# A change to a kernel

A Trainium2 kernel in raw Bass. Each change is traced through the code before it is run; then its result is given, and at the end why.

## The inputs

From the reference program:

~~~python
kernel_name = 'mk_flamingo_gated_d2_seqx_r2_d05e49'
~~~

The reference program's inputs, by name, type and shape:

~~~text
x: float32 [2, 2048, 512]
ctx_1024: float32 [2, 77, 512]
mask_BxS2_bf0: bool [2, 77]
g_xattn: float32 [2]
g_ffn: float32 [2]
L0_xattn_W: float32 [512, 512]
L0_xattn_b: float32 [512]
L0_ffn_w_up: float32 [2048, 512]
L0_ffn_w_down: float32 [512, 2048]
L1_xattn_Wq: float32 [512, 512]
L1_xattn_bq: float32 [512]
L1_xattn_Wkv: float32 [512, 1024]
L1_xattn_bkv: float32 [1024]
L1_xattn_Wout: float32 [512, 512]
L1_xattn_bout: float32 [512]
L1_ffn_gate_w: float32 [2048, 512]
L1_ffn_up_w: float32 [2048, 512]
L1_ffn_down_w: float32 [512, 2048]
L1_ffn_s_in: float32 [1]
L1_ffn_s_in_down: float32 [1]
~~~

## The kernel

This version passes the check below. Parts that the changes do not touch are left out, as marked.

~~~python
import numpy as np
import concourse.bass as bass
from concourse import mybir
from contextlib import ExitStack
F32, F16, BF16, F8 = mybir.dt.float32, mybir.dt.float16, mybir.dt.bfloat16, mybir.dt.float8e4
U8, U16, U32 = mybir.dt.uint8, mybir.dt.uint16, mybir.dt.uint32
ALU = mybir.AluOpType
ACT = mybir.ActivationFunctionType
AX = mybir.AxisListType
P = 128
B, S, D = 2, 2048, 512
M = 77
F = 2048
KD = D // P
KF = F // P
TILES = 4
T = TILES * P
GROUPS = B * S // T
HEADS, HD = 16, 32
HC = P // HD
NC = HEADS // HC
# ... lines 22 to 27 left out
FP4_PIECES = [(n, i) for n in range(3) for i in range(PIECES)]
QUANT_PARTS = 5
# ... lines 30 to 44 stand in the diff
TANH_UNITS = 4
# ... lines 46 to 59 left out
SLOT_Q = TILE_AT[-1] + 4
# ... lines 61 to 68 left out
PREP_SLOTS = SLOT_STATS1
# ... lines 70 to 82 stand in the diff
            return ctx.enter_context(nc.sbuf_tensor(name, shape, dt))
        w_up = sb("w_up", [P, KD, F], F8)
# ... lines 85 to 87 left out
        w_down = sb("w_down", [P, KF, D], BF16)
        w_q = [sb(f"w_q{i}", [P, KD, D], F16) for i in range(2)]
# ... lines 90 to 97 stand in the diff
        mrow = sb("mrow", [P, B, HC, M], BF16)
        borow = sb("borow", [P, D], F16)
        ident = sb("ident", [P, P], F32)
        ones = sb("ones", [P, 1], F32)
        powers = sb("powers", [P, 2, TILES], F32)
        def cols(name, n):
            return sb(name, [P, n], F32)
# ... lines 105 to 115 left out
        x3 = sb("x3", [P, TILES, D], F32)
        xt = [sb(f"xt{i}", [P, KD, T], F16) for i in range(2)]
        region = sb("region", [P, 2 * KF * T], F16)
        half = KF * T
        def f16_at(at, *dims):
            return region[:, at:at + dims[0] * dims[1]].rearrange("p (a b) -> p a b", a=dims[0])
        hn = [f16_at(i * 2 * F, 2, F) for i in range(2)]
        ht = [f16_at(half + i * 2 * F, 2, F).rearrange("p a (f t) -> p a f t", f=KF) for i in range(2)]
        stage_w = region[:, :].bitcast(F32)
# ... lines 125 to 145 stand in the diff
        stats = sb("stats", [P, 2, TILES, 6], F32)
        mv = sb("mv", [P, 2, TILES, 2], F32)
        ve, rstd = sb("ve", [P, 2, TILES], F32), sb("rstd", [P, 2, TILES], F32)
        rn, nm1, rs1, rr1 = (cols(n, TILES) for n in ("rn", "nm1", "rs1", "rr1"))
# ... lines 150 to 157 stand in the diff
        spare = pair[:, :, :].rearrange("p r f -> p (r f)").bitcast(F32)
        xqt = sb("xqt", [P, TILES, KD, P], BF16)
        hqt = sb("hqt", [P, KF, P], BF16)
        th = sb("th", [P, 2, D], F32)
# ... lines 162 to 179 left out
        spare_w = spare.rearrange("p (k d) -> p k d", k=KD)
# ... lines 181 to 194 stand in the diff
        sm = {n: ctx.enter_context(nc.semaphore("p_" + n)) for n in names}
        sg = {n: ctx.enter_context(nc.semaphore("g_" + n)) for n in per}
        def tile_at(n, lag):
            t, c = divmod(n - lag, NC)
            return t if c == NC - 1 and 0 <= t < TILES else None
# ... lines 200 to 206 stand in the diff
            eng.wait_ge(sg[name], g * per[name] + (per[name] if k is None else k) + ahead.get(name, 0))
        x_g_ap = x.rearrange("b (g t p) d -> g b p t d", t=TILES // B, p=P)
# ... lines 209 to 211 left out
        def _(sp):
            def load(dst, src, name):
                sp.dma_start(dst, src).then_inc(sm[name], 16)
# ... lines 215 to 233 left out
            sp.sem_inc(sg["stored"], ahead["stored"])
            load(wkv_s, chunks(wkv, KD), "loaded_kv")
            load(x3[0:M, 0:2, :], ctx_n, "loaded_kv")
# ... lines 237 to 242 stand in the diff
                load(stage_dn[i].rearrange("p (k d) -> p k d", k=KF // 2),
                     chunks(w_dn_t, KF)[:, i * KF // 2:(i + 1) * KF // 2, :], "loaded_dn")
            sp.wait_ge(sm["ctx_psum"], 3)
            load(stage_w.rearrange("p (k f) -> p k f", k=KD), chunks(w_up_t, KD), "loaded_up")
            load_x(0)
            sp.wait_ge(sm["split"], 1)
            for m, (n, i) in enumerate(FP4_PIECES):
                if m < 2:
                    sp.wait_ge(sm["ctx_done"], 2)
# ... lines 252 to 257 stand in the diff
                if n == 2:
                    sp.dma_start_transpose(w_down[:, :, i * P:(i + 1) * P], hq[:, :]).then_inc(sm["wt_done"], 16)
                else:
                    for t in range(TILES):
                        c = TILES * i + t
                        sp.dma_start_transpose((w_gate, w_gup)[n][:, :, c * P:(c + 1) * P],
                                               hq[:, t * D:(t + 1) * D]).then_inc(sm["wt_done"], 16)
# ... lines 265 to 271 left out
            for m, (n, i) in enumerate(FP4_PIECES):
                if m < 2:
                    sp.wait_ge(sm["wmax_part"], len(FP4_PIECES) - 1 + m)
                else:
                    sp.wait_ge(sm["piece_read"], m - 1)
# ... lines 277 to 279 left out
                if m in HT_AFTER:
# ... lines 281 to 286 stand in the diff
                    want(sp, "xqt", g, 16)
                sp.dma_start_transpose(xqt[:, 2 * h:2 * h + 2].rearrange("p t k c -> p (t k) c"),
                                       hq[:, 2 * h * D:2 * (h + 1) * D]).then_inc(sg["xqt"], 16)
# ... lines 290 to 299 left out
            def turns(g, g1):
# ... lines 301 to 306 left out
                if g1 is not None:
                    turn_ht(g1, 2)
                    turn_ht(g1, 3)
# ... lines 310 to 315 stand in the diff
                        turn_last(g, a)
            for g in range(GROUPS):
# ... lines 318 to 320 left out
        def _(pool):
# ... lines 322 to 329 left out
            eng.tensor_tensor(w_o[1][:, :, :], spare_w, w_o[0][:, :, :], ALU.subtract).then_inc(sm["wout_lo"], 1)
# ... lines 331 to 337 left out
            def root(stage, g):
                want(pool, f"var{stage}", g)
                eng.tensor_tensor(rstd[:, 0, :], ve[:, 0, :], powers[:, 0, :], ALU.pow).then_inc(sg[f"rstd{stage}"], 1)
            def root1(g, a):
                want(pool, "var1", g, a + 1)
                ts = slice(2 * a, 2 * a + 2)
                eng.tensor_tensor(rstd[:, 0, ts], ve[:, 0, ts], powers[:, 0, ts], ALU.pow).then_inc(sg["rstd1"], 1)
            def root4(g, a):
# ... lines 346 to 369 stand in the diff
                        ts = slice(2 * a, 2 * a + 2)
                        eng.tensor_tensor(rms[:, ts], ms[:, ts], powers[:, 1, ts], ALU.pow).then_inc(sg["rms"], 1)
# ... lines 372 to 386 left out
        def _(act):
# ... lines 388 to 405 left out
            def stage1(g, n):
                if (u := tile1_at(n, 1)) is not None:
                    x_hi(1, g, u)
                if (u := tile1_at(n, 3)) is not None:
                    want(act, "nm1", g, u + 1)
                    eng.activation(p1[:, u % 2, :], bank[u % 2][:, 0:M], ACT.Exp, bias=nm1[:, u:u + 1],
                                   accum_out=rs1[:, u:u + 1]).then_inc(sg["ex1"], 1)
                if (u := tile1_at(n, 4)) is not None:
                    want(act, "p1t", g, u + 1)
                    eng.activation(pt1[0][:, u % 2, :], bank[u % 2][0:M, P:2 * P], ACT.Copy).then_inc(sg["p1h"], 1)
# ... lines 416 to 418 left out
            def up(g, s):
                t, n = divmod(s, CHUNKS)
# ... lines 421 to 426 stand in the diff
                eng.activation(hn[0][:, t % 2, n * D:(n + 1) * D], bank[s % 2][:, :], ACT.Gelu).then_inc(sg["hh"], 1)
                want(act, "g32", g, s + 1)
                eng.activation(sq[:, :], g32[:, s % 2, :], ACT.Square,
                               accum_out=ssq[:, t, n:n + 1]).then_inc(sg["sq"], 1)
            def tanh4(g, u):
# ... lines 432 to 434 left out
                eng.activation(th[:, u % 2, :], bank[4][:, :], ACT.Tanh, scale=half_cg[:, :]).then_inc(sg["th"], 1)
            def silu4(g, u):
# ... lines 437 to 439 left out
                eng.activation(th[:, u % 2, :], bank[4][:, :], ACT.Silu, scale=cg[:, :]).then_inc(sg["th"], 1)
            def query(g, c):
# ... lines 442 to 472 stand in the diff
                        want(act, "out3", g, t)
                    eng.activation(ot[0], bank[3][:, :].rearrange("p (k t) -> p k t", k=KD),
                                   ACT.Copy).then_inc(sg["oth"], 1)
# ... lines 476 to 492 left out
            def phase_b(g, s4):
                for s in range(SLOTS):
# ... lines 495 to 500 left out
                    for t in T3_AT.get(s, ()):
# ... lines 502 to 511 stand in the diff
                phase_a(g, g + 1)
# ... lines 513 to 520 left out
        def _(dve):
            eng = nc.vector
            steps = [0]
            def done(ins):
                steps[0] += 1
                ins.then_inc(sm["dve_step"], 1)
            def settle():
                dve.wait_ge(sm["dve_step"], steps[0])
            def split(hi, lo, src):
# ... lines 530 to 539 stand in the diff
            for i in range(2):
                done(eng.tensor_copy(b0_two[:, :, i], b0[:, :]))
            dve.wait_ge(sm["ctx_psum"], 1)
# ... lines 543 to 548 left out
            for c in range(KD):
                src = bank[2 + c // 2][:, 256 * (c % 2):256 * (c % 2) + B * M].rearrange("p (b m) -> p b m", b=B)
# ... lines 551 to 555 left out
            done(eng.tensor_copy(crow[0:1], hi2[0:1]))
            dve.wait_ge(sm["loaded_q"], 16)
# ... lines 558 to 564 stand in the diff
                settle()
                split(vals0[0][:, b, :], vals0[1][:, b, :], sq[0:M, :])
# ... lines 567 to 570 left out
            for h in range(HC):
                done(eng.tensor_scalar(mrow[0:1, :, h, :], mask_b, -3e38, 10.0, ALU.mult, ALU.mult))
# ... lines 573 to 596 stand in the diff
                dve.wait_ge(sm[name], 16 * len(stages))
                dve.wait_ge(sm["wsum_all"], n)
# ... lines 599 to 799 left out
            def prepare(m, q):
# ... lines 801 to 807 left out
                if q == QUANT_PARTS - 1 and m:
# ... lines 809 to 845 stand in the diff
                        want(dve, "stored", g - 1)
                    eng.scalar_tensor_tensor(x3[:, t, :], bank[3][:, :], tg[:, 1:2], xb[:, t, :],
                                             ALU.mult, ALU.add).then_inc(sg["x3"], 1)
# ... lines 849 to 866 left out
            def phase_b(g, s4):
                if s4 is not None:
                    norm_stats(4, s4, (2, 3))
                for s in range(SLOTS):
# ... lines 871 to 889 left out
                    if SLOT_Q < s <= SLOT_Q + NC:
                        c = s - SLOT_Q - 1
                        want(dve, "qh", g, c + 1)
                        eng.tensor_tensor(qt[1][:, c, :], q32[:, c % 2, :], qt[0][:, c, :],
# ... lines 894 to 902 stand in the diff
                        for m, q in PREP_AT.get(s, []):
# ... lines 904 to 1002 left out
        def _(pe):
            mm, tr = nc.tensor.matmul, nc.tensor.transpose
            def product(out, pairs):
                for n, (lhs, rhs) in enumerate(pairs):
                    last = mm(out, lhs, rhs, start=(n == 0), stop=(n == len(pairs) - 1))
                return last
            pe.wait_ge(sm["loaded_w0t"], 2 * 16)
            for c in range(KD):
                cs = slice(c * P, (c + 1) * P)
                last = product(bank[6 + c // 2][:, 256 * (c % 2):256 * (c % 2) + B * M],
                               [(w0t_s[:, k, cs], ct[:, k, :]) for k in range(KD)])
            last.then_inc(sm["ctx_psum"], 1)
            pe.wait_ge(sm["loaded_w0"], 16)
            pe.wait_ge(sm["ctx_done"], 1)
            for c in range(KD):
                product(bank[2 + c // 2][:, 256 * (c % 2):256 * (c % 2) + B * M],
# ... lines 1019 to 1025 stand in the diff
            for b in range(B):
                last = product(bank[4 + b][0:M, :],
                               [(ct[:, k, b * M:(b + 1) * M], wkv_s[:, k, D:2 * D]) for k in range(KD)])
            last.then_inc(sm["ctx_psum"], 1)
# ... lines 1030 to 1039 stand in the diff
                elif stage == 3:
                    want(pe, "hh", g)
                for k in range(KD):
                    last = tr(state_bank(stage, t)[:, k * P:(k + 1) * P], xn[:, t, k * P:(k + 1) * P], ident[:, :])
                last.then_inc(sg[f"tr{stage}"], 1)
            def stage1(g, n):
# ... lines 1046 to 1054 left out
                if (u := tile1_at(n, 3)) is not None:
                    want(pe, "ex1", g, u + 1)
                    tr(bank[u % 2][0:M, P:2 * P], p1[:, u % 2, :], ident[:, :]).then_inc(sg["p1t"], 1)
                if (u := tile1_at(n, 5)) is not None:
                    b = u // 2
                    want(pe, "p1l", g, u + 1)
                    product(bank[u % 2][:, :], [(pt1[0][:, u % 2, :], vals0[0][:, b, :]),
                                                (pt1[0][:, u % 2, :], vals0[1][:, b, :]),
# ... lines 1063 to 1071 stand in the diff
                t, n = divmod(s, CHUNKS)
# ... lines 1073 to 1079 stand in the diff
                        want(pe, "xl2", g, t + 1)
                ts = slice(t * P, (t + 1) * P)
                for h in halves:
                    for k in range(h * KD // 2, (h + 1) * KD // 2):
                        for i in range(2):
                            last = mm(bank[s % 2][:, :], xt[i][:, k, ts], w_up[:, k, n * D:(n + 1) * D],
# ... lines 1086 to 1101 left out
            def gate_up(g, u):
                t, n = divmod(u, 4)
                ns = slice(n * D, (n + 1) * D)
                for i, (w, read) in enumerate(((w_gate, "hg"), (w_gup, "hid"))):
# ... lines 1106 to 1109 left out
                            want(pe, read, g, u)
# ... lines 1111 to 1123 stand in the diff
                if q == 0:
                    want(pe, "qh", g + 1)
                    want(pe, "hqt", g)
                for k in range(4 * q, 4 * q + 4):
                    last = mm(bank[3][:, :], hqt[:, k, :], w_down[:, k, :], start=(k == 0), stop=(k == KF - 1))
                if q == 3:
                    last.then_inc(sg["dn4"], 1)
            def query(g, c):
# ... lines 1132 to 1135 left out
                cs = slice(c * P, (c + 1) * P)
                product(bank[2 + c % 2][:, :],
                        [pr for k in range(KD) for pr in ((w_q[0][:, k, cs], xt[0][:, k, :]),
                                                          (w_q[0][:, k, cs], xt[1][:, k, :]),
                                                          (w_q[1][:, k, cs], xt[0][:, k, :]))]).then_inc(sg["qp"], 1)
# ... lines 1141 to 1185 stand in the diff
                        want(pe, "x3", g, t)
                    elif g:
                        want(pe, "out4", g - 1)
# ... lines 1189 to 1195 stand in the diff
                            [pr for k in range(KD) for pr in ((ot[0][:, k, :], w_o[0][:, k, :]),
                                                              (ot[0][:, k, :], w_o[1][:, k, :]),
                                                              (ot[1][:, k, :], w_o[0][:, k, :]))]
                            + [(row_one[:, :], borow[:, :])]).then_inc(sg["out3"], 1)
# ... lines 1200 to 1207 left out
            def phase_b(g, s4):
                for s in range(SLOTS):
# ... lines 1210 to 1213 left out
                    for kind, k, halves in FILL_AT.get(s, ()):
                        if kind == "up":
                            up(g, k, halves)
                        else:
# ... lines 1218 to 1226 stand in the diff
                        query(g, s - SLOT_Q)
                    if s4 is not None and s in DOWN4_LAST:
# ... lines 1229 to 1234 stand in the diff
                phase_a(g, g + 1)
# ... lines 1236 to 1249 left out
def kernel(x, ctx_1024, mask_BxS2_bf0, g_xattn, g_ffn, L0_xattn_W, L0_xattn_b, L0_ffn_w_up, L0_ffn_w_down,
# ... lines 1251 to 1254 left out
    def rows(a, n):
# ... lines 1256 to 1258 left out
    ctx_1024 = np.asarray(ctx_1024)
# ... lines 1260 to 1266 stand in the diff
        w_up_t=np.asarray(L0_ffn_w_up).T, w_dn_t=np.asarray(L0_ffn_w_down).T,
        wq=L1_xattn_Wq, bq_c=by_chunk(np.asarray(L1_xattn_bq)),
# ... lines 1269 to 1275 stand in the diff
        ins[f"in_{name}"] = a
# ... lines 1277 to 1280 left out
~~~

## The check

Each version is built for the chip and then run in the instruction-level simulator with its race detector on. The run must end, and the outputs must be finite and agree with the reference within bounds. A version can fail by a data race, a semaphore race, a deadlock, NaN or inf, wrong values, a read of memory that it has not written, or a refusal by the build. The simulator fills memory that was never written with NaN and refuses most reads of bytes that still belong to an earlier tile.

## Change 1, to the kernel above

~~~diff
--- before.py
+++ after.py
@@ -30,15 +30,21 @@
 START1 = (0, 1, 6, 7)
 STATS1_AT = {2: (2,), 3: (3,)}
 NORM1_AT = 5
-LATE_QUANT, LATE_DOWN, LATE_OUT = 2, (4, 5, 6, 7), 8
+LATE_QUANT, LATE_DOWN, LATE_OUT = 0, (3, 4, 5, 6), 7
 VAR2_AT = START1[-1] + 7
 NORM2_AT = VAR2_AT + 2
 T2_AT = NORM2_AT + 1
 UPS_A = 8
-UP_AT = {T2_AT + 1 + i: i for i in range(UPS_A)}
-VAR4_AT = TILES * NC + 1
-X4_STEPS = {VAR4_AT + 2: (0, 1), VAR4_AT + 3: (2,), VAR4_AT + 4: (3,), VAR4_AT + 5: (4,)}
-STEPS = max(TILES * NC + 10, T2_AT + 1 + UPS_A)
+UP_AT = {T2_AT + 2 + i: i for i in range(UPS_A)}
+LAG_MX, LAG_S = 1, 5
+LAG_V = LAG_S + 2
+LAG_ON, LAG_OT, LAG_OTL, LAG_OUT, LAG_X3 = (LAG_V + i for i in (1, 2, 3, 4, 5))
+VAR4_AT = NC + NC - 1 + LAG_X3 + 1
+X4_STEPS = {VAR4_AT + 1: (0, 1), VAR4_AT + 2: (2,), VAR4_AT + 3: (3,), VAR4_AT + 4: (4,)}
+STEPS = TILES * NC + LAG_X3
+HE = HD + 1
+OA, OB_AT = 12, HC * M
+MXR = 48
 CHUNKS = F // D
 UP_SLOTS = TILES * CHUNKS
 TILE_AT = (1, 6, 11, 16)
@@ -70,13 +76,12 @@
 PREPS = [(m, q) for m in range(len(FP4_PIECES)) for q in range(2, QUANT_PARTS)]
 PREP_AT = {s: PREPS[len(PREPS) * s // PREP_SLOTS:len(PREPS) * (s + 1) // PREP_SLOTS] for s in range(PREP_SLOTS)}
 POOL_MS = {UPS_A + 5: 0, UP_SLOTS: 1}
-ROOT4_AFTER = UPS_A - 2
 HT_AFTER = {3: 0, 4: 1, 6: 2, 8: 3}
 WT_AT = [16 * (TILES * min(m, 2 * PIECES) + max(m - 2 * PIECES, 0)) for m in range(len(FP4_PIECES) + 1)]
 WT_DONE = WT_AT[-1]
 RADD = bass.bass_isa.ReduceOp.add
 RMAX = bass.bass_isa.ReduceOp.max
-def build(nc, x, ctx_t, ctx_n, mask, gates, s_in_r, w0, w0_t, b0_c, w_up_t, w_dn_t, wq, bq_c, wkv, bk_c,
+def build(nc, x, ctx_t, ctx_n, mask, gates, s_in_r, w0, w0_t, b0_c, w_up_t, w_dn_t, wq, bq_c, wkv, bk_c, mask_t,
           bv_r, wout, bout_r, gate_w, up_w, down_w, out):
     with ExitStack() as ctx:
         def sb(name, shape, dt):
@@ -90,8 +95,12 @@
         w_o = [sb(f"w_o{i}", [P, KD, D], F16) for i in range(2)]
         keys0 = [sb(f"keys0{i}", [P, KD, B, M], F16) for i in range(2)]
         vals0 = [sb(f"vals0{i}", [M, B, D], F16) for i in range(2)]
-        keys1 = [sb(f"keys1{i}", [P, B, NC, HC, M], F16) for i in range(2)]
-        vals1 = [sb(f"vals1{i}", [M, B, D], F16) for i in range(2)]
+        kst = sb("kst", [3 * HD, HEADS, B * M], F16)
+        vals1 = sb("vals1", [M, B, HEADS, HE], F16)
+        vals1_lo = sb("vals1_lo", [M, B, D], F16)
+        sel = sb("sel", [P, HEADS], BF16)
+        mx = sb("mx", [P, 2, P], BF16)
+        mask_u8, mcol = sb("mask_u8", [M, B], U8), sb("mcol", [M, B], F32)
         row_one = sb("row_one", [P, P], F16)
         crow = sb("crow", [P, B, M], F16)
         row_one_b = sb("row_one_b", [P, P], BF16)
@@ -125,21 +134,20 @@
         stage_dn = [w[:, :, :].rearrange("p k f -> p (k f)").bitcast(F32) for w in (w_gate, w_gup)]
         def f32_at(at, n):
             return region[:, at:at + 2 * n].bitcast(F32)
-        qt = [region[:, i * KD * T:(i + 1) * KD * T].rearrange("p (c t) -> p c t", c=NC) for i in range(2)]
-        q32 = f32_at(2 * KD * T, 2 * T).rearrange("p (r t) -> p r t", r=2)
-        at = 2 * KD * T + 4 * T
-        pt3 = [region[:, at + i * 2 * HC * P:at + (i + 1) * 2 * HC * P].rearrange("p (r h t) -> p r h t", r=2, h=HC)
+        qt = [region[:, i * 2 * F:i * 2 * F + F].rearrange("p (c t) -> p c t", c=NC) for i in range(2)]
+        p32 = f32_at(F, 2 * HC * P).rearrange("p (r n) -> p r n", r=2)
+        pt3 = [region[:, 3 * F + i * 2 * HC * P:3 * F + (i + 1) * 2 * HC * P].rearrange("p (r n) -> p r n", r=2)
                for i in range(2)]
         xn = f32_at(half, TILES * D).rearrange("p (t d) -> p t d", t=TILES)
-        at = half + 2 * TILES * D
-        p3 = f32_at(at, 2 * HC * M).rearrange("p (r h m) -> p r h m", r=2, h=HC)
-        at += 4 * HC * M
+        on3 = f32_at(2 * half - 4 * D, D)
         ot = [region[:, 2 * half - (2 - i) * D:2 * half - (1 - i) * D].rearrange("p (k t) -> p k t", k=KD)
               for i in range(2)]
-        assert at <= 2 * half - 2 * D
+        qs = sb("qs", [3 * HD, HEADS, T], F16)
         g32 = sb("g32", [P, 2, T], F32)
-        sq, acc = sb("sq", [P, T], F32), sb("acc", [P, T], F32)
-        on3 = acc[:, :]
+        q32 = g32
+        k_stage = [g32[:, :, :].rearrange("p a d -> p (a d)").bitcast(F16)[:, i * NC * B * M:(i + 1) * NC * B * M]
+                   .rearrange("p (c n) -> p c n", c=NC) for i in range(2)]
+        sq = sb("sq", [P, T], F32)
         p1 = sq[:, 0:2 * M].rearrange("p (t m) -> p t m", t=2)
         pt1 = [sq[0:M, 2 * M + i * P:2 * M + (i + 1) * P].bitcast(F16).rearrange("p (r t) -> p r t", r=2)
                for i in range(2)]
@@ -150,8 +158,8 @@
         ms, rms, rr2 = (cols(n, TILES) for n in ("ms", "rms", "rr2"))
         ssq = sb("ssq", [P, TILES, CHUNKS], F32)
         ve2, sdev = sb("ve2", [P, 2, TILES], F32), sb("sdev", [P, 2, TILES], F32)
-        nm3 = sb("nm3", [P, 2, HC], F32)
-        rs3, rr3 = sb("rs3", [P, 2, HEADS], F32), cols("rr3", HEADS)
+        nm3 = sb("nm3", [P, 2, MXR], F32)
+        rr3 = cols("rr3", HEADS)
         hid = sb("hid", [P, F], F32)
         pair = sb("pair", [P, 2, F], F16)
         code_all, hq = pair[:, 0, :], pair[:, 1, :].bitcast(BF16)
@@ -181,14 +189,14 @@
         hid_w = hid[:, :].rearrange("p (k d) -> p k d", k=KD)
         bank = [ctx.enter_context(nc.psum_tensor(f"bank{i}", [P, D], F32)) for i in range(8)]
         names = ("pool_step pool_const dve_step loaded_small loaded_w0 loaded_w0t loaded_b0 loaded_kv loaded_q "
-                 "loaded_o loaded_up loaded_dn loaded_piece0 loaded_piece1 split wout_hi wout_lo ctx_psum ctx_done tern_part tern_done wsum_all "
+                 "loaded_o loaded_up loaded_dn loaded_piece0 loaded_piece1 split wout_hi wout_lo ctx_psum ctx_done stacked_k tern_part tern_done wsum_all "
                  "wmax_part wmax_all piece_read piece_codes wt_done last_turn0 last_turn1 tanh_done").split()
         per = dict(xin=32, var1=2, var2=1, var3=1, var4=2, rstd1=2, rstd2=1, rstd3=1, rstd4=2,
                    xn1=4, xn2=4, xn3=4, tr1=4, tr2=4, tr3=4, xh1=4, xh2=4, xh3=4, xl1=4, xl2=4, xl3=4,
                    sc1=4, nm1=4, ex1=4, p1t=4, p1h=4, p1l=4, o1=4, x1=4,
                    up=16, g32=16, hh=16, hl=16, sq=16, ms=2, rms=2, ht_even=64, ht_odd=64, dn=4, x2=4,
-                   qp=4, q32=4, qh=4, ql=4, sc3=16, nm3=16, p3=16, p3t=16, p3h=16,
-                   p3l=16, o3=16, on3=4, ott=4, oth=4, otl=4, out3=4, x3=4,
+                   qp=4, q32=4, qh=4, ql=4, stacked0=192, stacked1=192, sc3=16, nm3=16, nmc=4, nmt=4, mh=4, ml=4,
+                   s3=16, p3=16, p3l=16, o3=16, on3=4, ott=4, oth=4, otl=4, out3=4, x3=4,
                    xq=2, xqt=32, gu=16, th=16, gate=16, hg=TANH_UNITS, hid=16, hq=4, hqt=64, dn4=4,
                    out4=4, stored=32)
         ahead = dict(stored=per["stored"])
@@ -200,7 +208,9 @@
         def tile1_at(n, lag):
             return START1.index(n - lag) if n - lag in START1 else None
         def state_bank(stage, t):
-            return bank[t % 2 + (4 if stage == 2 and t >= 2 else 0)]
+            return bank[t % 2]
+        def o_parts(t):
+            return ((0, OA, bank[2][:, 0:OA * HE]), (OA, HEADS, bank[4 + t % 2][:, OB_AT:OB_AT + (HEADS - OA) * HE]))
         def want_ht(eng, g, t):
             want(eng, ("ht_even", "ht_odd")[t % 2], g, 32 * (t // 2 + 1))
         def want(eng, name, g, k=None):
@@ -237,6 +247,7 @@
             load(x3[0:M, 2, :], bv_r, "loaded_kv")
             load(x3[0:2, 3, :], bout_r, "loaded_kv")
             load(mask_b, mask, "loaded_kv")
+            load(mask_u8[:, :], mask_t, "loaded_kv")
             load(hid_w, chunks(wq, KD), "loaded_q")
             load(spare.rearrange("p (k d) -> p k d", k=KD), chunks(wout, KD), "loaded_o")
             for i in range(2):
@@ -252,6 +263,11 @@
                 else:
                     sp.wait_ge(sm["wmax_part"], m - 1)
                 load_piece(piece_in[m % 2], n, i, m)
+                if m == 1:
+                    for r in range(3):
+                        for j in range(HC):
+                            sp.dma_start(kst[HD * r:HD * (r + 1), :, :].rearrange("p (c j) n -> p c j n", j=HC)[:, :, j, :],
+                                         k_stage[r % 2][HD * j:HD * (j + 1)]).then_inc(sm["stacked_k"], 16)
             def turn(m):
                 n, i = FP4_PIECES[m]
                 sp.wait_ge(sm["piece_codes"], m + 1)
@@ -281,6 +297,17 @@
                     turn_ht(0, HT_AFTER[m])
             for m in (-2, -1):
                 turn(len(FP4_PIECES) + m)
+            def stack_q(g):
+                want_ht(sp, g, 2)
+                want_ht(sp, g, 3)
+                for a in range(2):
+                    cs = slice(2 * a, 2 * a + 2)
+                    for r, made, i in ((0, "qh", 0), (1, "qh", 0), (2, "ql", 1)):
+                        want(sp, made, g, 2 * a + 2)
+                        for j in range(HC):
+                            dst = qs[HD * r:HD * (r + 1), :, :].rearrange("p (c j) t -> p c j t", j=HC)[:, cs, j, :]
+                            sp.dma_start(dst, qt[i][HD * j:HD * (j + 1), cs, :]).then_inc(sg[f"stacked{a}"], 16)
+            stack_q(0)
             def turn_x(g, h):
                 want(sp, "xq", g, h + 1)
                 if h:
@@ -310,6 +337,7 @@
                 turn_h(g, 1)
                 turn_h(g, 2)
                 if g1 is not None:
+                    stack_q(g1)
                     turn_h(g, 3)
                 else:
                     for a in range(2):
@@ -346,24 +374,36 @@
                 want(pool, "var4", g, a + 1)
                 eng.tensor_tensor(rstd[:, 1, 2 * a:2 * a + 2], ve[:, 1, 2 * a:2 * a + 2], powers[:, 0, 0:2],
                                   ALU.pow).then_inc(sg["rstd4"], 1)
+            def low3(g, m):
+                want(pool, "p3", g, m + 1)
+                eng.tensor_tensor(pt3[1][0:M, m % 2, :], p32[0:M, m % 2, :], pt3[0][0:M, m % 2, :],
+                                  ALU.subtract).then_inc(sg["p3l"], 1)
+            def low(g, s):
+                t, n = divmod(s, CHUNKS)
+                ns = slice(n * D, (n + 1) * D)
+                want(pool, "hh", g, s + 1)
+                if t >= 2 and n == 0:
+                    want_ht(pool, g, t - 2)
+                eng.tensor_tensor(hn[1][:, t % 2, ns], g32[:, s % 2, :], hn[0][:, t % 2, ns],
+                                  ALU.subtract).then_inc(sg["hl"], 1)
             def phase_a(g3, g1):
-                if g1 is not None:
-                    root1(g1, 1)
-                    want(pool, "var2", g1)
-                    eng.tensor_tensor(sdev[:, :, :], ve2[:, :, :], powers[:, :, :], ALU.pow).then_inc(sg["rstd2"], 1)
-                if g3 is not None:
-                    root4(g3, 0)
+                for n in range(STEPS):
+                    if g1 is not None and n == max(STATS1_AT):
+                        root1(g1, 1)
+                    if g1 is not None and n == VAR2_AT:
+                        want(pool, "var2", g1)
+                        eng.tensor_tensor(sdev[:, :, :], ve2[:, :, :], powers[:, :, :], ALU.pow).then_inc(sg["rstd2"], 1)
+                    if g3 is not None and 0 <= n - LAG_S < TILES * NC:
+                        low3(g3, n - LAG_S)
+                    if g3 is not None and n == VAR4_AT:
+                        root4(g3, 0)
+                    if g1 is not None and n in UP_AT:
+                        low(g1, UP_AT[n])
             def phase_b(g, s4):
-                for s in range(UP_SLOTS):
-                    t, n = divmod(s, CHUNKS)
-                    ns = slice(n * D, (n + 1) * D)
-                    want(pool, "hh", g, s + 1)
-                    if t >= 2 and n == 0:
-                        want_ht(pool, g, t - 2)
-                    eng.tensor_tensor(hn[1][:, t % 2, ns], g32[:, s % 2, :], hn[0][:, t % 2, ns],
-                                      ALU.subtract).then_inc(sg["hl"], 1)
-                    if s4 is not None and s == ROOT4_AFTER:
-                        root4(s4, 1)
+                if s4 is not None:
+                    root4(s4, 1)
+                for s in range(UPS_A, UP_SLOTS):
+                    low(g, s)
                     if s + 1 in POOL_MS:
                         a = POOL_MS[s + 1]
                         want(pool, "ms", g, a + 1)
@@ -421,6 +461,8 @@
                 want(act, "up", g, s + 1)
                 if s >= 2:
                     want(act, "hl", g, s - 1)
+                elif g:
+                    want(act, "ql", g - 1)
                 eng.activation(g32[:, s % 2, :], bank[s % 2][:, :], ACT.Gelu).then_inc(sg["g32"], 1)
                 if t >= 2 and n == 0:
                     want_ht(act, g, t - 2)
@@ -442,31 +484,31 @@
                 want(act, "qp", g, c + 1)
                 if c >= 2:
                     want(act, "ql", g, c - 1)
+                else:
+                    want(act, "hl", g)
                 eng.activation(q32[:, c % 2, :], bank[2 + c % 2][:, :], ACT.Identity,
                                bias=bq[:, c:c + 1]).then_inc(sg["q32"], 1)
                 eng.activation(qt[0][:, c, :], bank[2 + c % 2][:, :], ACT.Identity,
                                bias=bq[:, c:c + 1]).then_inc(sg["qh"], 1)
-            def powers_of(g, n):
-                want(act, "nm3", g, n + 1)
-                if n >= 2:
-                    want(act, "p3t", g, n - 1)
-                t, c = divmod(n, NC)
-                for j in range(HC):
-                    h = HC * c + j
-                    last = eng.activation(p3[:, n % 2, j, :], bank[4 + n % 2][:, j * M:(j + 1) * M], ACT.Exp,
-                                          bias=nm3[:, n % 2, j:j + 1], accum_out=rs3[:, t % 2, h:h + 1])
-                last.then_inc(sg["p3"], 1)
+            def powers_of(g, m):
+                b = m // NC // 2
+                want(act, "s3", g, m + 1)
+                if m >= 2:
+                    want(act, "p3l", g, m - 1)
+                eng.activation(p32[0:M, m % 2, :], bank[6 + m % 2][0:M, :], ACT.Exp, bias=mcol[:, b:b + 1])
+                if m >= 2:
+                    want(act, "o3", g, m - 1)
+                eng.activation(pt3[0][0:M, m % 2, :], bank[6 + m % 2][0:M, :], ACT.Exp,
+                               bias=mcol[:, b:b + 1]).then_inc(sg["p3"], 1)
             def attend(g, n):
-                if 2 <= n <= TILES * NC + 1:
-                    m = n - 2
-                    want(act, "p3t", g, m + 1)
-                    if m >= 2:
-                        want(act, "o3", g, m - 1)
-                    eng.activation(pt3[0][0:M, m % 2], bank[6 + m % 2][0:M, :].rearrange("p (h t) -> p h t", h=HC),
-                                   ACT.Copy).then_inc(sg["p3h"], 1)
-                if 0 < n < TILES * NC:
-                    powers_of(g, n)
-                t = tile_at(n, 6)
+                t = tile_at(n, LAG_MX)
+                if t is not None:
+                    want(act, "nmt", g, t + 1)
+                    eng.activation(mx[0:MXR, t % 2, :], bank[4 + t % 2][0:MXR, OB_AT:OB_AT + P],
+                                   ACT.Copy).then_inc(sg["mh"], 1)
+                if 0 <= n - LAG_S < TILES * NC:
+                    powers_of(g, n - LAG_S)
+                t = tile_at(n, LAG_OT)
                 if t is not None:
                     want(act, "ott", g, t + 1)
                     if t:
@@ -502,10 +544,9 @@
                         x_hi(3, g, t)
                     if s == SLOT_STORE0 and s4 is not None:
                         store(s4, 0)
-                    if s == SLOT_Q + NC - 1:
-                        powers_of(g, 0)
                     if SLOT_Q <= s < SLOT_Q + NC:
                         query(g, s - SLOT_Q)
+            act.wait_ge(sm["stacked_k"], 3 * HC * 16)
             phase_a(None, 0)
             phase_b(0, None)
             for g in range(GROUPS - 1):
@@ -530,10 +571,14 @@
                 done(eng.tensor_copy(hi, src))
                 settle()
                 done(eng.tensor_tensor(lo, src, hi, ALU.subtract))
-            for a in (row_one, crow, borow, keys1[0], keys1[1], mrow, row_one_b):
+            for a in (row_one, crow, borow, mrow, row_one_b, sel, mx, nm3):
                 done(eng.memset(a[:], 0.0))
             done(eng.memset(ones[:, :], 1.0))
+            done(eng.memset(vals1[:], 1.0))
             settle()
+            dve.wait_ge(sm["pool_const"], 1)
+            for at in (0, HD):
+                done(eng.tensor_copy(sel[at:at + HEADS, :], ident[at:at + HEADS, at:at + HEADS]))
             done(eng.memset(row_one[0:2, :], 1.0))
             done(eng.memset(row_one_b[0:1, :], 1.0))
             dve.wait_ge(sm["loaded_b0"], 16)
@@ -558,7 +603,8 @@
             done(eng.tensor_copy(w_q[0][:, :, :], hid_w))
             settle()
             eng.tensor_tensor(w_q[1][:, :, :], hid_w, w_q[0][:, :, :], ALU.subtract).then_inc(sm["split"], 1)
-            dve.wait_ge(sm["loaded_kv"], 5 * 16)
+            dve.wait_ge(sm["loaded_kv"], 6 * 16)
+            done(eng.tensor_scalar(mcol[:, :], mask_u8[:, :], -3e38, None, ALU.mult))
             dve.wait_ge(sm["tanh_done"], 1)
             for b in range(B):
                 done(eng.tensor_scalar(sq[0:M, :], x3[0:M, b, :], tg[0:M, 0:1], None, ALU.mult))
@@ -573,24 +619,19 @@
             settle()
             dve.wait_ge(sm["ctx_psum"], 3)
             dve.wait_ge(sm["loaded_small"], 4 * 16)
-            kt = acc[:, 0:B * M]
+            kt = th[:, 1, 0:B * M]
+            k_hi, k_lo = k_stage
             for c in range(NC):
                 done(eng.tensor_scalar(kt, bank[c // 2][:, 256 * (c % 2):256 * (c % 2) + B * M], bk[:, c:c + 1], HD ** -0.5,
                                        ALU.add, ALU.mult))
                 settle()
-                for i in range(2):
-                    for j in range(HC):
-                        rows = slice(HD * j, HD * (j + 1))
-                        src = kt[rows].rearrange("p (b m) -> p b m", b=B)
-                        if i == 0:
-                            done(eng.tensor_copy(keys1[0][rows, :, c, j, :], src))
-                        else:
-                            done(eng.tensor_tensor(keys1[1][rows, :, c, j, :], src, keys1[0][rows, :, c, j, :], ALU.subtract))
-                    settle()
+                split(k_stage[0][:, c, :], k_stage[1][:, c, :], kt)
+                settle()
             for b in range(B):
                 done(eng.tensor_tensor(sq[0:M, :], bank[4 + b][0:M, :], x3[0:M, 2, :], ALU.add))
                 settle()
-                split(vals1[0][:, b, :], vals1[1][:, b, :], sq[0:M, :])
+                heads = sq[0:M, :].rearrange("p (h e) -> p h e", h=HEADS)
+                split(vals1[:, b, :, 0:HD], vals1_lo[:, b, :].rearrange("p (h e) -> p h e", h=HEADS), heads)
                 settle()
             eng.memset(th[0:1, 0, 0:1], 0.0).then_inc(sm["ctx_done"], 1)
             for n, i, w, name, stages in ((1, 1, w_dn, "loaded_dn", stage_dn), (2, 0, w_up, "loaded_up", [stage_w])):
@@ -809,37 +850,44 @@
                     dve.wait_ge(sm["wt_done"], WT_AT[m])
                 quantise(piece_in[m % 2], None, None, [q], sm["piece_codes"], m)
             def row_max(g, n):
+                t, c = divmod(n, NC)
                 want(dve, "sc3", g, n + 1)
-                eng.tensor_reduce(nm3[:, n % 2, :], bank[4 + n % 2][:, 0:HC * M].rearrange("p (h m) -> p h m", h=HC),
+                if t >= 2 and c == 0:
+                    want(dve, "nmt", g, t - 1)
+                eng.tensor_reduce(nm3[:, t % 2, HC * c:HC * (c + 1)], bank[4 + n % 2][:, 0:HC * M].rearrange("p (h m) -> p h m", h=HC),
                                   AX.X, ALU.max, negate=True).then_inc(sg["nm3"], 1)
             def attend(g, n):
-                t = tile_at(n, 5)
+                t = tile_at(n, LAG_ON)
                 if t is not None:
                     want(dve, "o3", g, NC * t + NC)
                     if t:
                         want(dve, "ott", g, t)
-                    eng.tensor_tensor(on3[:, :].rearrange("p (h e) -> p h e", h=HEADS),
-                                      bank[2][:, :].rearrange("p (h e) -> p h e", h=HEADS),
-                                      rr3[:, :].unsqueeze(2).to_broadcast([P, HEADS, HD]),
-                                      ALU.mult).then_inc(sg["on3"], 1)
-                if 2 <= n < TILES * NC:
+                    parts = [(slice(h0, h1), src.rearrange("p (h e) -> p h e", e=HE)) for h0, h1, src in o_parts(t)]
+                    for hs, src in parts:
+                        done(eng.reciprocal(rr3[:, hs], src[:, :, HD]))
+                    settle()
+                    for hs, src in parts:
+                        last = eng.tensor_tensor(on3.rearrange("p (h e) -> p h e", h=HEADS)[:, hs], src[:, :, 0:HD],
+                                                 rr3[:, hs].unsqueeze(2).to_broadcast([P, hs.stop - hs.start, HD]),
+                                                 ALU.mult)
+                    last.then_inc(sg["on3"], 1)
+                if n < TILES * NC:
                     row_max(g, n)
-                if 3 <= n <= TILES * NC + 2:
-                    m = n - 3
-                    want(dve, "p3h", g, m + 1)
-                    eng.tensor_tensor(pt3[1][0:M, m % 2], bank[6 + m % 2][0:M, :].rearrange("p (h t) -> p h t", h=HC),
-                                      pt3[0][0:M, m % 2], ALU.subtract).then_inc(sg["p3l"], 1)
-                t = tile_at(n, 3)
+                t = tile_at(n, 0)
                 if t is not None:
-                    want(dve, "p3", g, NC * t + NC)
-                    done(eng.reciprocal(rr3[:, :], rs3[:, t % 2, :]))
-                    settle()
-                t = tile_at(n, 7)
+                    want(dve, "nm3", g, NC * (t + 1))
+                    eng.tensor_copy(nm3[:, t % 2, HD:HD + HEADS], nm3[:, t % 2, 0:HEADS]).then_inc(sg["nmc"], 1)
+                t = tile_at(n, LAG_MX)
+                if t is not None:
+                    want(dve, "mh", g, t + 1)
+                    eng.tensor_tensor(mx[HD:HD + HEADS, t % 2, :], bank[4 + t % 2][HD:HD + HEADS, OB_AT:OB_AT + P],
+                                      mx[HD:HD + HEADS, t % 2, :], ALU.subtract).then_inc(sg["ml"], 1)
+                t = tile_at(n, LAG_OTL)
                 if t is not None:
                     want(dve, "oth", g, t + 1)
                     eng.tensor_tensor(ot[1], bank[3][:, :].rearrange("p (k t) -> p k t", k=KD), ot[0],
                                       ALU.subtract).then_inc(sg["otl"], 1)
-                t = tile_at(n, 9)
+                t = tile_at(n, LAG_X3)
                 if t is not None:
                     want(dve, "out3", g, t + 1)
                     if t == 0:
@@ -894,9 +942,6 @@
                                           ALU.subtract).then_inc(sg["ql"], 1)
                     if s == SLOT_NORM1 and g + 1 < GROUPS:
                         norm(1, g + 1, xin, (0, 1))
-                    if s == SLOT_Q + NC - 1:
-                        row_max(g, 0)
-                        row_max(g, 1)
                     if s4 is None:
                         if s in SLOT_MS:
                             mean_square(g, SLOT_MS[s])
@@ -1019,7 +1064,7 @@
                         [(w0_s[:, k, c * P:(c + 1) * P], et[:, k, :]) for k in range(KD)])
             product(bank[6][0:2, 0:B * M],
                     [(b0_two[:, k, :], et[:, k, :]) for k in range(KD)]).then_inc(sm["ctx_psum"], 1)
-            pe.wait_ge(sm["loaded_kv"], 5 * 16)
+            pe.wait_ge(sm["loaded_kv"], 6 * 16)
             for c in range(NC):
                 product(bank[c // 2][:, 256 * (c % 2):256 * (c % 2) + B * M],
                         [(wkv_s[:, k, c * P:(c + 1) * P], ct[:, k, :]) for k in range(KD)])
@@ -1030,10 +1075,7 @@
             pe.wait_ge(sm["tern_done"], 3)
             def x_t(stage, g, t):
                 want(pe, f"xn{stage}", g, t + 1)
-                if t >= 2 and stage == 2:
-                    if g:
-                        want(pe, "p3", g - 1)
-                elif t >= 2:
+                if t >= 2:
                     want(pe, *(("x1", g, t - 1) if stage == 1 else (f"xl{stage}", g, t - 1)))
                 elif stage == 2:
                     want(pe, "x1", g, t + 3)
@@ -1063,9 +1105,8 @@
                                                 (pt1[1][:, u % 2, :], vals0[0][:, b, :])]).then_inc(sg["o1"], 1)
                 if (u := tile1_at(n, 0)) is not None:
                     x_t(1, g, u)
-                if n == T2_AT:
-                    for t in range(TILES):
-                        x_t(2, g, t)
+                for t in {T2_AT: (0, 1), T2_AT + 1: (2, 3)}.get(n, ()):
+                    x_t(2, g, t)
                 if n in UP_AT:
                     up(g, UP_AT[n])
             def up(g, s, halves=(0, 1)):
@@ -1073,7 +1114,7 @@
                 if 0 not in halves:
                     pass
                 elif s < 2:
-                    want(pe, "xl2", g, s + 1)
+                    want(pe, "xl2", g, s + 3)
                 else:
                     want(pe, "hh", g, s - 1)
                     if n == 0 and t >= 2:
@@ -1111,13 +1152,11 @@
                     if n == 0 and t % 2 == 0 and i == 0:
                         want(pe, "xqt", g, 16 * (t // 2 + 1))
                     if u == 0 and i == 0:
-                        want(pe, "p3", g)
-                        if g + 1 < GROUPS:
-                            want(pe, "xl2", g + 1)
+                        want(pe, "on3", g)
                     last = product(bank[4 + i][:, :], [(xqt[:, t, k, :], w[:, k, ns]) for k in range(KD)])
                     last.then_inc(sg["gate" if i == 0 else "gu"], 1)
             def down4(g, t):
-                want(pe, *(("out4", g, t) if t else ("p3l", g)))
+                want(pe, *(("out4", g, t) if t else ("p3", g)))
                 want(pe, "hqt", g, 16 * (t + 1))
                 product(bank[7][:, :], [(hqt[:, k, :], w_down[:, k, :]) for k in range(KF)]).then_inc(sg["dn4"], 1)
             def late_down(g, q):
@@ -1141,45 +1180,64 @@
             def scores(g, n):
                 t, c = divmod(n, NC)
                 b = t // 2
-                if t == 0:
-                    want(pe, "ql", g, c + 1)
+                if t == 0 and c % 2 == 0:
+                    want(pe, f"stacked{c // 2}", g)
                 if n == 0 and g:
                     want(pe, "hid", g - 1)
                 if n >= 2:
-                    want(pe, "p3", g, n - 1)
-                sl = slice(t * P, (t + 1) * P)
-                k_hi, k_lo = (a[:, b, c].rearrange("p h m -> p (h m)") for a in keys1)
-                product(bank[4 + n % 2][:, 0:HC * M],
-                        [(qt[0][:, c, sl], k_hi), (qt[0][:, c, sl], k_lo), (qt[1][:, c, sl], k_hi),
-                         (row_one_b[:, :], mrow[:, b].rearrange("p h m -> p (h m)"))]).then_inc(sg["sc3"], 1)
+                    want(pe, "nm3", g, n - 1)
+                at = bank[4 + n % 2]
+                mm(at[:, 0:HC * M], row_one_b[:, :], mrow[:, b].rearrange("p h m -> p (h m)"), start=True, stop=False)
+                for j in range(HC):
+                    last = mm(at[:, j * M:(j + 1) * M], qs[:, HC * c + j, t * P:(t + 1) * P],
+                              kst[:, HC * c + j, b * M:(b + 1) * M], start=False, stop=(j == HC - 1))
+                last.then_inc(sg["sc3"], 1)
+            def turn_max(g, t):
+                want(pe, "nmc", g, t + 1)
+                if t >= 2:
+                    want(pe, "on3", g, t - 1)
+                tr(bank[4 + t % 2][0:MXR, OB_AT:OB_AT + P], nm3[:, t % 2, :], ident[:, :]).then_inc(sg["nmt"], 1)
+            def shifted_scores(g, m):
+                t, c = divmod(m, NC)
+                b = t // 2
+                if c == 0:
+                    want(pe, "ml", g, t + 1)
+                if m >= 2:
+                    want(pe, "p3", g, m - 1)
+                elif m == 1 and g:
+                    want(pe, "out4", g - 1, TILES - 1)
+                for j in range(HC):
+                    h = HC * c + j
+                    last = product(bank[6 + m % 2][0:M, j * P:(j + 1) * P],
+                                   [(kst[:, h, b * M:(b + 1) * M], qs[:, h, t * P:(t + 1) * P]),
+                                    (sel[0:MXR, h:h + 1].to_broadcast([MXR, M]), mx[0:MXR, t % 2, :])])
+                last.then_inc(sg["s3"], 1)
+            def weigh(g, m):
+                t, c = divmod(m, NC)
+                b = t // 2
+                want(pe, "p3l", g, m + 1)
+                if c == 0 and t:
+                    want(pe, "on3", g, t)
+                for j in range(HC):
+                    h = HC * c + j
+                    h0, _, part = o_parts(t)[h >= OA]
+                    at = HE * (h - h0)
+                    p_hi, p_lo = (a[0:M, m % 2, j * P:(j + 1) * P] for a in pt3)
+                    mm(part[:, at:at + HE], p_hi, vals1[:, b, h, :], start=True, stop=False)
+                    mm(part[:, at:at + HD], p_hi, vals1_lo[:, b, h * HD:(h + 1) * HD], start=False, stop=False)
+                    last = mm(part[:, at:at + HE], p_lo, vals1[:, b, h, :], start=False, stop=True)
+                last.then_inc(sg["o3"], 1)
             def attend(g, n):
-                if 2 <= n < TILES * NC:
+                t = tile_at(n, LAG_MX)
+                if t is not None:
+                    turn_max(g, t)
+                if n < TILES * NC:
                     scores(g, n)
-                if 4 <= n <= TILES * NC + 3:
-                    m = n - 4
-                    t, c = divmod(m, NC)
-                    b = t // 2
-                    want(pe, "p3l", g, m + 1)
-                    if c == 0 and t:
-                        want(pe, "on3", g, t)
-                    for j in range(HC):
-                        h = HC * c + j
-                        es = slice(h * HD, (h + 1) * HD)
-                        last = product(bank[2][:, es], [(pt3[0][0:M, m % 2, j, :], vals1[0][:, b, es]),
-                                                        (pt3[0][0:M, m % 2, j, :], vals1[1][:, b, es]),
-                                                        (pt3[1][0:M, m % 2, j, :], vals1[0][:, b, es])])
-                    last.then_inc(sg["o3"], 1)
-                if 2 <= n <= TILES * NC + 1:
-                    m = n - 2
-                    want(pe, "p3", g, m + 1)
-                    if m >= 2:
-                        want(pe, "p3l", g, m - 1)
-                    elif m == 1 and g:
-                        want(pe, "out4", g - 1, TILES - 1)
-                    for j in range(HC):
-                        last = tr(bank[6 + m % 2][0:M, j * P:(j + 1) * P], p3[:, m % 2, j, :], ident[:, :])
-                    last.then_inc(sg["p3t"], 1)
-                t = tile_at(n, 6)
+                if 0 <= n - LAG_S < TILES * NC:
+                    shifted_scores(g, n - LAG_S)
+                if 0 <= n - LAG_V < TILES * NC:
+                    weigh(g, n - LAG_V)
+                t = tile_at(n, LAG_OT)
                 if t is not None:
                     want(pe, "on3", g, t + 1)
                     if t:
@@ -1189,7 +1247,7 @@
                     for k in range(KD):
                         last = tr(bank[3][:, k * P:(k + 1) * P], on3[:, k * P:(k + 1) * P], ident[:, :])
                     last.then_inc(sg["ott"], 1)
-                t = tile_at(n, 8)
+                t = tile_at(n, LAG_OUT)
                 if t is not None:
                     want(pe, "otl", g, t + 1)
                     product(bank[3][:, :],
@@ -1218,9 +1276,6 @@
                             down(g, *divmod(k, 4), s4 is None, halves)
                     for t in T3_AT.get(s, ()):
                         x_t(3, g, t)
-                    if s == SLOT_Q + NC - 1:
-                        scores(g, 0)
-                        scores(g, 1)
                     if SLOT_Q <= s < SLOT_Q + NC:
                         if s == SLOT_Q:
                             want(pe, "xl3", g)
@@ -1229,6 +1284,7 @@
                         down4(s4, DOWN4_LAST[s])
             phase_a(None, 0)
             phase_b(0, None)
+            pe.wait_ge(sm["stacked_k"], 3 * HC * 16)
             pe.wait_ge(sm["piece_codes"], len(FP4_PIECES))
             pe.wait_ge(sm["wt_done"], WT_DONE)
             for g in range(GROUPS - 1):
@@ -1260,7 +1316,7 @@
     bkv = np.asarray(L1_xattn_bkv)
     arrays = dict(
         x=x, ctx_t=ctx_1024.transpose(2, 0, 1), ctx_n=ctx_1024.transpose(1, 0, 2),
-        mask=np.asarray(mask_BxS2_bf0)[None],
+        mask=np.asarray(mask_BxS2_bf0)[None], mask_t=np.asarray(mask_BxS2_bf0).T,
         gates=rows(np.concatenate([np.asarray(g_xattn), np.asarray(g_ffn)]), P),
         s_in_r=rows(np.concatenate([np.asarray(L1_ffn_s_in), np.asarray(L1_ffn_s_in_down)]), P),
         w0=L0_xattn_W, w0_t=np.asarray(L0_xattn_W).T, b0_c=by_chunk(np.asarray(L0_xattn_b)),
@@ -1269,7 +1325,7 @@
         wkv=L1_xattn_Wkv, bk_c=by_chunk(bkv[:D]), bv_r=rows(bkv[D:], M),
         wout=L1_xattn_Wout, bout_r=rows(np.asarray(L1_xattn_bout), 2),
         gate_w=L1_ffn_gate_w, up_w=L1_ffn_up_w, down_w=L1_ffn_down_w)
-    nc = bacc.Bacc("TRN2", target_bir_lowering=False, num_devices=1)
+    nc = bacc.Bacc("TRN2", target_bir_lowering=False, num_devices=1, dynamic_dma_scratch_size=1024)
     ins, args = {}, {}
     for name, a in arrays.items():
         a = np.ascontiguousarray(a)
~~~

### Trace

1. The diff, hunk by hunk.
- Constants: new lags 1, 5, 7, 8 to 12; STEPS = 16+12 = 28; UP_AT covers 18..25; late work moves earlier.
- Buffers: `kst`, `qs`, `vals1` with 33 columns per head, `vals1_lo`, `sel`, `mx`, `mask_u8`, `mcol`. `keys1`, `p3`, `rs3` and `acc` go.
- Region: `qt`, `pt3` and `on3` move, `p32` is new; `q32` and `k_stage` alias `g32`.
- Semaphores: `stacked_k`, `stacked0/1`, `nmc`, `nmt`, `mh`, `ml`, `s3` are added; `p3t` and `p3h` go.
- SP: mask load, 12 key stacking DMAs, `stack_q`.
- Pool: `low3` is new; `low` also runs in phase_a.
- ACT: `powers_of` makes transposed exponentials; a copy to `mx`.
- DVE: set-up, row maxima, `on3` with reciprocals, the low half of `mx`.
- PE: stage 2 uses banks 0/1; scores, `turn_max`, `shifted_scores`, `weigh`.
- Host: `mask_t`, scratch size 1024.

2. Is the stacking algebra right? The `kst` row blocks are k_stage[0], [1], [0], i.e. hi, lo, hi. The `qs` blocks are qh, qh, ql. The K=96 product gives qh·khi + qh·klo + ql·khi, the old three terms. Head h = 4c+j comes from partitions 32j..32j+31 of chunk c, which matches the DMA views. `k_stage` needs 2·4·154 = 1232 f16 of the 2048 in `g32`.

3. Are the key DMAs ordered? For m < 2 SP waits `ctx_done` 2; the printed increment follows `settle()` after both splits. Twelve DMAs give 192, and ACT waits `3 * HC * 16` = 192 before its first Gelu into `g32`. PE waits for the same value before its first scores. Each stacked semaphore gets 3·4·16 = 192 per group, equal to `per`. `qh` and `ql` for the next group come after PE has run the old group's scores, so `qs` is free when rewritten.

4. Does the region overlap live data? Hn[0] is 0..4095 and hn[1] is 4096..8191 in f16 elements. `qt[0]` is 0..2047, `p32` 2048..4095, `qt[1]` 4096..6143, `pt3` 6144..8191. In phase_a up(4) at n=22 writes hn[0] slot 1, over `p32`. The last reader, low3(15), is at Pool n=20, before low(2). ACT up(4) waits `hl` for s-1 = 3, which is low(2)'s increment. That closes `p32`. Pool low(4) writes 6144..6655, read by weigh(14) at PE n=21; low(4) needs hh 5, which needs PE up(4) at n=22. Low(5) covers slot 1 of pt3[0], read by weigh(15) at n=22, and up(5) is n=23. Both are ordered.

5. Do `p32` and `pt3` rotate safely? Powers(m) waits `p3l` m-1, so low3(m-2) has read `p32`. The `pt3[0]` write waits `o3` m-1, so weigh(m-2) has finished. low3(m) waits p3 m+1, which follows that wait, so `pt3[1]` is covered too. Before the first powers, `stack_q` waits for the transposes of tiles 2 and 3, and scores wait for the stacked data.

6. `on3` lies at 14336..15359 and `ot` above it, both inside ht[1] slot 1. turn_ht(g1, 1) could write there while out3(3) reads `ot` at n=26. Its wait is in left-out lines; `ot` did not move.

7. Max shift. Row_max fills 16 columns of `nm3`; the copy fills 32..47; 16..31 stay zero from the memset. Transposed, rows 0..15 give hi and rows 32..47 give lo. `sel` is the identity at both places, so the product adds hi+lo of the negated maximum. Normalisation uses the sum of the same exponentials through the ones column, so rounding of the shift cancels. Masked columns get -3e38 and become 0. Legality: DVE starts at partitions 0 and 32, and each VectorE instruction has at most one PSUM tensor input.

8. Deadlock walk. At n=3 DVE makes nmc 1; at n=4 PE turn_max then scores(4); ACT `mh` after `nmt`; DVE row_max(4), then `ml`. At n=5 shifted(0) needs ml 1. At n=7 shifted(2) needs p3 1 and weigh(0) needs p3l 1; ACT powers(2) needs o3 1, made by that weigh(0). At n=12 turn_max(2) needs nmc 3 and on3 1, issued by DVE at n=11. The last tile has on3 at n=23, ott 24, otl 25, out3 26, x3 27, inside 28 steps. Stage 2 now splits its transposes over n=17 and 18, while out3 for tile 1 at n=18 needs DVE's n=17 otl. Whether DVE's attend comes before its stage-1 work is left out.

9. Do PSUM groups spoil one another? Bank 4+t%2 holds scores at 0..307, and maxima at 308..435 or the last four heads at 308..439. The Trainium skill's PSUM page says a `first_mm` clears the bits of the whole bank, not its data. Each score group and each head's three matmuls run unbroken on PE, so no open sum is cut. The four shifted products in a bank are also sequential. Bank 2 holds 12·33 = 396 columns.

10. Can two engines be in one bank? PE turn_max(0) writes bank 4 at n=4 and signals `nmt`. Scores(4) follows into bank 4, columns 0..307, with `want(pe, "nm3", g, n - 1)` already met, while ACT copies columns 308..435. Weigh(3) at n=10 likewise writes bank 4 beside row_max(10). Nothing orders these pairs. The skill calls two engines in one bank × quadrant a collision even at disjoint columns, so this is a chip hazard. The bytes are disjoint: overwriting 308.. waits for `on3` t-1, and `mh`/`ml` finish before weigh through shifted_scores. Whether the check tracks bytes or whole banks is not settled by the printed lines.

11. Other removed waits. `gate_up` drops xl2 since stage 2 left banks 4/5; its on3 wait follows all row_max and both `mx` reads. `up(0)` waits xl2 3 and `up(1)` xl2 4, matching the last users of banks 0 and 1. `q32` waits all of `hl`; the next Gelu waits `ql`. x_t(2, 0) waits x1 3, and x_t(2, 2) waits xl2 1.

12. Space. `qs` adds 16384 bytes, `kst` replaces 9856 by 4928, `acc` frees 2048, and small tiles add about 1 KiB: about 10 KiB net. The smaller DMA scratch frees about 15 KiB. `loaded_kv` has six loads and both waits say 6·16.

13. Weighing. Byte-level orders, counts, algebra and the traced lags close. The riskiest new access is the shared bank 4/5 of step 10, whose bytes are guarded by `want(pe, "on3", g, t - 1)` and `ml` but whose bank is not; a check by whole bank would give B. Next is the unseen order at n=17. The forecast is a pass, with substantial weight left on a bank conflict.

Verdict before the run: it passes the check (chance of passing: 62 in 100).

### Result

The version failed with a data race.

~~~text
PsumBankConflict: PSUM bank conflict (core 0): Activation READ(bank4) and the earlier PE WRITE(bank4) both use PSUM bank 4, partitions 0-31, and nothing orders them: the earlier instruction is PE instruction #541 and engine Activation is only synchronized with PE instructions through #536.
Prior Instruction I-9138 :  PE Matmult out=[dt.float32@bank4_set+231:[[512, 128], [1, 77]]] in=[dt.float16@kst_set+462:[[2464, 96], [1, 77]], dt.float16@qs_set+1664:[[8192, 96], [1, 128]]] start_tensor_calc=False stop_tensor_calc=True tile_size=(128, 128) tile_position=(0, 0)  update:S[g_sc3]++1
Current Instruction I-1570 : ACT Activation wait:S[g_nmt]>=1 out=[dt.bfloat16@mx_set:[[256, 48], [1, 128]]] in=[dt.float32@bank4_set+308:[[512, 48], [1, 128]], 0, 1, 0] func=ActivationFunctionType.Copy  update:S[g_mh]++1
~~~

## Trying a fix

Step 10 found it: PE #541 is the last head product of `scores(4)` (columns 231..307), #536 `turn_max(0)`, the ACT read `mh`. Bank 5 suits every maximum and late head: waiting in bank 4 would deadlock, `ml` following `row_max(4)`. `weigh` and `on3` need the same ordering.

~~~diff
--- before.py
+++ after.py
@@ -211,5 +211,5 @@
             return bank[t % 2]
         def o_parts(t):
-            return ((0, OA, bank[2][:, 0:OA * HE]), (OA, HEADS, bank[4 + t % 2][:, OB_AT:OB_AT + (HEADS - OA) * HE]))
+            return ((0, OA, bank[2][:, 0:OA * HE]), (OA, HEADS, bank[5][:, OB_AT:OB_AT + (HEADS - OA) * HE]))
         def want_ht(eng, g, t):
             want(eng, ("ht_even", "ht_odd")[t % 2], g, 32 * (t // 2 + 1))
@@ -505,5 +505,5 @@
                 if t is not None:
                     want(act, "nmt", g, t + 1)
-                    eng.activation(mx[0:MXR, t % 2, :], bank[4 + t % 2][0:MXR, OB_AT:OB_AT + P],
+                    eng.activation(mx[0:MXR, t % 2, :], bank[5][0:MXR, OB_AT:OB_AT + P],
                                    ACT.Copy).then_inc(sg["mh"], 1)
                 if 0 <= n - LAG_S < TILES * NC:
@@ -881,5 +881,5 @@
                 if t is not None:
                     want(dve, "mh", g, t + 1)
-                    eng.tensor_tensor(mx[HD:HD + HEADS, t % 2, :], bank[4 + t % 2][HD:HD + HEADS, OB_AT:OB_AT + P],
+                    eng.tensor_tensor(mx[HD:HD + HEADS, t % 2, :], bank[5][HD:HD + HEADS, OB_AT:OB_AT + P],
                                       mx[HD:HD + HEADS, t % 2, :], ALU.subtract).then_inc(sg["ml"], 1)
                 t = tile_at(n, LAG_OTL)
@@ -1187,4 +1187,8 @@
                 if n >= 2:
                     want(pe, "nm3", g, n - 1)
+                if c == 1 and t:
+                    want(pe, "ml", g, t)
+                if c == NC - 1 and t >= 2:
+                    want(pe, "on3", g, t - 1)
                 at = bank[4 + n % 2]
                 mm(at[:, 0:HC * M], row_one_b[:, :], mrow[:, b].rearrange("p h m -> p (h m)"), start=True, stop=False)
@@ -1197,5 +1201,5 @@
                 if t >= 2:
                     want(pe, "on3", g, t - 1)
-                tr(bank[4 + t % 2][0:MXR, OB_AT:OB_AT + P], nm3[:, t % 2, :], ident[:, :]).then_inc(sg["nmt"], 1)
+                tr(bank[5][0:MXR, OB_AT:OB_AT + P], nm3[:, t % 2, :], ident[:, :]).then_inc(sg["nmt"], 1)
             def shifted_scores(g, m):
                 t, c = divmod(m, NC)
@@ -1217,4 +1221,6 @@
                 b = t // 2
                 want(pe, "p3l", g, m + 1)
+                if c == NC - 1:
+                    want(pe, "nm3", g, min(m + LAG_V, TILES * NC))
                 if c == 0 and t:
                     want(pe, "on3", g, t)
~~~

Bank 4 now holds scores alone. In bank 5, scores 5, 9 and 13 follow `ml`, scores 11 and 15 follow `on3`, and the late heads follow `row_max` 9, 13 and 15. Each wait names work of an earlier step, except `on3`, for which `weigh` already waits in that step, so no cycle appears. No space changes. The left-out step order, notably around n=17, and a conflict hidden behind the first remain the risks. Chance of passing: 73 in 100.

The patched version passed the check.

The run confirms that every bank conflict the check can see is gone; the version was not run on a chip. The patch cures the fault: bank 5's reads and writes are now ordered by `ml`, `on3` and `nm3`. It gives up placing maxima and late heads by tile parity: scores 5, 11 and 13, in bank 5, could run beside the reads for tiles 0 and 2 in bank 4, and now wait for them. That bank 4 holds scores alone is true of the attention steps only: `gate_up` still writes its gate product there, and `tanh4` and `silu4` read it. No run tested the new waits in `scores` and `weigh` one by one.

## Why change 1 failed

The unit that decides the case is the bank × 32-partition quadrant, not the byte. The Trainium skill's PSUM page gives it: where accesses by two engines overlap in time there, it reports `PSUM_COLLISION` and mostly wrong data for a reader, disjoint columns included. A run on a chip could thus go wrong too. Before the change, banks 4 and 5 held the scores and, after the last of them, the stage-2 transposes of tiles 2 and 3; PE's reuse by later scores waited for `p3`.

The trace in hindsight. Step 10 found the exact pair, `scores(4)` against ACT's copy after `turn_max(0)`, and said "Nothing orders these pairs". It then discounted it with "Whether the check tracks bytes or whole banks is not settled by the printed lines". The stated check does not say how its race detector treats PSUM banks, but the PSUM page's rule was available before the run, and the step itself cites it. Step 13 repeated the error by forecasting a pass with the pair still open, so the forecast should have been a failure by data race.

Step 10's second pair, `weigh(3)` into bank 4 beside `row_max(10)`, is a further conflict by the same rule; the message does not name it. In the patched version those heads go to bank 5, after `row_max(9)`, while `row_max(10)` reads bank 4. Step 9's claim about accumulation bits holds, but it does not address collisions.

Step 1 is wrong that `UP_AT` covers 18..25: `T2_AT` is 17 and the new line adds 2, so it covers 19..26. Step 4 therefore places up(4) and up(5) one step early, at n=22 and 23 instead of 23 and 24; its orderings still hold, with one more step of margin. Step 1 is also wrong that `pt3` moves: its old start, `2 * KD * T + 4 * T`, and its new one, `3 * F`, are both 6144, and only its shape changes.

To carry over. When a change packs a second user into unused columns of a PSUM bank, require that every pair of accesses by different engines to that bank × 32-partition quadrant be ordered, by a wait or through a chain of waits; disjoint columns close nothing.
